# A change to a kernel

A Trainium2 kernel in raw Bass. Each change is traced through the code before it is run; then its result is given, and at the end why.

## The inputs

From the reference program:

~~~python
kernel_name = 'mk_metaformer_d1_conv_nchw128_3f357b'
~~~

The reference program's inputs, by name, type and shape:

~~~text
x: float32 [64, 128, 28, 28]
L0_conv_th_w: float32 [32, 128]
L0_conv_th_s: float32 [32]
L0_conv_th_b: float32 [32]
L0_conv_ph_w: float32 [32, 128]
L0_conv_ph_s: float32 [32]
L0_conv_ph_b: float32 [32]
L0_conv_ggs_w: float32 [196, 1568]
L0_conv_ggs_s: float32 [196]
L0_conv_ggs_b: float32 [196]
L0_conv_gxs_w: float32 [32, 128]
L0_conv_gxs_s: float32 [32]
L0_conv_gxs_b: float32 [32]
L0_conv_ws1_w: float32 [49, 197]
L0_conv_ws1_s: float32 [49]
L0_conv_ws1_b: float32 [49]
L0_conv_ws2_w: float32 [1, 49]
L0_conv_ws2_s: float32 [1]
L0_conv_ws2_b: float32 [1]
L0_conv_thc_w: float32 [196, 784]
L0_conv_thc_s: float32 [196]
L0_conv_thc_b: float32 [196]
L0_conv_phc_w: float32 [196, 784]
L0_conv_phc_s: float32 [196]
L0_conv_phc_b: float32 [196]
L0_conv_ggc_w: float32 [32, 256]
L0_conv_ggc_s: float32 [32]
L0_conv_ggc_b: float32 [32]
L0_conv_gxc_w: float32 [196, 784]
L0_conv_gxc_s: float32 [196]
L0_conv_gxc_b: float32 [196]
L0_conv_wc1_w: float32 [8, 33]
L0_conv_wc1_s: float32 [8]
L0_conv_wc1_b: float32 [8]
L0_conv_wc2_w: float32 [1, 8]
L0_conv_wc2_s: float32 [1]
L0_conv_wc2_b: float32 [1]
L0_ffn_router_w: float32 [128, 8]
L0_ffn_router_b: float32 [8]
L0_ffn_expert_w: float32 [8, 128, 128]
L0_ffn_expert_b: float32 [8, 128]
~~~

## The kernel

This version passes the check below. Parts that the changes do not touch are left out, as marked.

~~~python
from contextlib import ExitStack
import concourse.bass as bass
from concourse import mybir
ALU = mybir.AluOpType
ACT = mybir.ActivationFunctionType
F32 = mybir.dt.float32
F32R = mybir.dt.float32r
BF16 = mybir.dt.bfloat16
AX_X = mybir.AxisListType.X
BATCH, C, HH, WW = 64, 128, 28, 28
S = HH * WW
T, NT = 112, 7
IC, IS = C // 4, S // 4
DS, DC = (1 + IS) // 4, (1 + IC) // 4
E = 8
# ... lines 16 to 21 stand in the diff
MT = 5
EPS1, EPS2 = 1e-6, 1e-5
# ... lines 24 to 75 left out
TILES = -(-PAIR * S // 128)
FLAT = ((0, 3), (3, 6), (6, 9), (9, TILES))
HALF = E // 2
RING = 4
STAT, ROUTE = 6, 17
DEPTH = 6
PER = dict(x_tok_filled=4, scale_filled=4, tp_filled=2, gx_filled=2, tp_tok_filled=2, mix_filled=1, joint_filled=8,
# ... lines 83 to 85 left out
           slogit_read=1, chan_ready=3, gram_ready=2, jc_ready=1, clogit_read=1, x2_ready=4, stats2_ready=4,
           centred_ready=4, logit_ready=1, rlogit_read=1, out_ready=4,
           tp_hi_ready=2, tp_lo_ready=2, mix_hi_ready=1, mix_lo_ready=1,
           stat1=STAT, stat2=STAT, stats1_ready=1, rstd1_ready=1, rstd2_ready=1,
           mean2_ready=1, std2_ready=1, shift_ready=1, xh_ready=4, xl_ready=4,
           szlogit_ready=1, sexp_ready=1, x1_ready=2, x1_hi_ready=2, x1_lo_ready=2,
           hc_ready=1, clogit_filled=1, czlogit_ready=1, cexp_ready=1, cgate=2, sgate=3, rgap_ready=1, rexp_ready=1,
           gatev_ready=1, route=ROUTE, stats1_read=2,
           low_filled=TILES, high_filled=TILES, low_gated=TILES, high_gated=TILES,
           half_sum=TILES, token_ready=TILES)
def cols(q):
    return slice(QUART[q][0] * T, QUART[q][1] * T)
def metaformer_kernel(nc, a, out):
    with ExitStack() as ctx:
        def sb(name, shape, dt=F32):
            return ctx.enter_context(nc.sbuf_tensor(name, shape, dt))
        sems = {}
        def sem(name):
            if name not in sems:
                sems[name] = ctx.enter_context(nc.semaphore(name))
            return sems[name]
        rot = [ctx.enter_context(nc.psum_tensor(f"rot{i}", [128, 512], F32)) for i in range(NB)]
        low = [ctx.enter_context(nc.psum_tensor(f"low{i}", [128, 512], F32)) for i in range(2)]
        high = [ctx.enter_context(nc.psum_tensor(f"high{i}", [128, 512], F32)) for i in range(2)]
        ident = sb("ident", [128, 128])
# ... lines 111 to 113 left out
        wggs = sb("wggs", [T, NT, 2 * IS])
        bggs = sb("bggs", [128, 2])
# ... lines 116 to 124 stand in the diff
        wwc1 = sb("wwc1", [PAIR * IC, IC])
        wwc1g = sb("wwc1g", [128, 3, IC])
        bwc1 = sb("bwc1", [PAIR * IC, 1])
        wwc2 = sb("wwc2", [PAIR * IC, PAIR])
# ... lines 129 to 133 left out
        mhalf = sb("mhalf", [128, 2 * NT])
        xin = sb("xin", [C, PAIR, S])
        x2 = [sb(f"x2_{p}", [C, PAIR, S]) for p in range(2)]
# ... lines 137 to 149 stand in the diff
        std2 = sb("std2", [128, TILES])
        shift = sb("shift", [128, TILES])
        y_ch = sb("y_ch", [C, PAIR, S])
        tp = sb("tp", [128, S])
        tp_h = sb("tp_h", [128, S], F32R)
        tp_l = sb("tp_l", [128, S], F32R)
        tp_tok = sb("tp_tok", [T, NT, 128])
        mix = sb("mix", [128, IS])
        mix_h = sb("mix_h", [128, IS], F32R)
        mix_l = sb("mix_l", [128, IS], F32R)
# ... lines 160 to 172 stand in the diff
        hc = sb("hc", [PAIR * IC, C])
        cz = sb("cz", [C, 4, PAIR])
        cg = sb("cg", [C, PAIR])
# ... lines 176 to 179 left out
        first = sb("first", [128, TILES, E])
        second = sb("second", [128, TILES, E])
        mx = sb("mx", [128, 8, TILES])
        gv = [sb(f"gv{p}", [128, TILES, E]) for p in range(2)]
# ... lines 184 to 192 stand in the diff
        def opening(k, p, back):
            return isinstance(k, int) and 2 * k + p == back
        def par(p, back):
# ... lines 196 to 201 stand in the diff
            eng.wait_ge(sem(name), k * (2 * PER[name]) + ((p - back) * PER[name] + n))
        def rows(i):
            return min(128, PAIR * S - 128 * i)
        def span(f):
            return slice(128 * FLAT[f][0], min(128 * FLAT[f][1], PAIR * S))
        def flat(v):
            return v[:, :, :].rearrange("p b s -> p (b s)")
# ... lines 209 to 214 left out
        def bank(use, k, p, back):
            return rot[((2 * k + p - back + USES[INDEX[use]][1]) * NU + INDEX[use]) % NB]
# ... lines 217 to 230 left out
        rawc_all = [x2[0][:, 0, :], x2[0][:, 1, :], x2[1][:, 0, :], x2[1][:, 1, :], cen[:, 0, :]]
        raw_ggs = [otok[0:98, :, :].rearrange("p i c -> p (i c)")[:, 0:2 * S],
                   tok[1][0:98, :, :, :].rearrange("p j b c -> p (j b c)")[:, 0:2 * S]]
        scrap = cen[:, 1, :]
        room = part[:, :, :, :].rearrange("p r e c -> p (r e c)")
        spare = chan[:, :, :, :].rearrange("p m b c -> p (m b c)")
        raw_w3 = spare[0:3 * IC, 0:C]
        raw_s3 = scrap[0:3 * IC, 0:1]
        mean_w3 = scrap[0:3 * IC, 80:81]
        raw_sggs = scrap[0:98, 1:3]
# ... lines 241 to 247 stand in the diff
        raw_wc1 = scrap[0:DC, 16:17 + IC]
        pad_wc1 = spare[0:DC, 7 * C:10 * C].rearrange("p (t c) -> p t c", t=3)
        raw_swc1 = scrap[0:DC, 12:13]
        raw_sbc = scrap[:, 13:15]
# ... lines 252 to 261 left out
        small = [
# ... lines 263 to 270 left out
            (raw_ws1[:, :], a["ws1_w"]), (raw_sws1[:, :], col(a["ws1_s"])), (bws1[0:DS, :], col(a["ws1_b"])),
# ... lines 272 to 278 stand in the diff
            (raw_eb, a["expert_b"].rearrange("(o e) c -> o (e c)", o=1)),
# ... lines 280 to 293 left out
        for m, r, w, lo, hi in stack:
# ... lines 295 to 297 left out
        spaces = low + high
# ... lines 299 to 302 left out
        def _(sp):
# ... lines 304 to 309 left out
            def step(sp, k, p, ahead=False):
                def turn(back):
                    return 2 * k + p - back
# ... lines 313 to 317 left out
                def load_residual(back):
                    if live(k, p, back):
                        o = par(p, back)
                        if live(k, p, back + 2):
                            sp.wait_ge(sem(f"stored{o}"), (k + (p - back - o) // 2) * (16 * PAIR))
                        else:
                            sp.wait_ge(sem("wide_filled"), 2 * MT)
                        load_x(sp, x2[o], "x2_loaded", k, p, back)
                def store(b, back):
                    if live(k, p, back):
                        need(sp, "out_ready", k, p, (3, 4)[b], back)
                        img = (2 * k + (p - back)) * PAIR + b
                        sp.dma_start(o_dram[bass.ds(img, 1)].rearrange("b c s -> c b s"), x2[par(p, back)][:, b:b + 1, :])\
                          .then_inc(sem(f"stored{par(p, back)}"), 16)
                def row_out(name, src, back):
# ... lines 333 to 343 stand in the diff
                def rstd_in(back):
# ... lines 345 to 358 stand in the diff
                    return
# ... lines 360 to 368 left out
            for dst, src in wide[12:]:
                sp.dma_start(dst, src).then_inc(sem("wide_loaded"), 16)
            for dst, src in expert:
                sp.dma_start(dst, src).then_inc(sem("expert_loaded"), 16)
            steps(sp, step)
            for p in range(2):
                sp.wait_ge(sem(f"stored{p}"), 16 * PAIR * UNITS // 2)
        @block.gpsimd
        def _(pool):
            nc.gpsimd.memset(cen[:, 0, :], 0.0).then_inc(sem("zeroed"), 1)
# ... lines 379 to 381 left out
            nc.gpsimd.memset(wws2[:, :], 0.0).then_inc(sem("zeroed"), 1)
# ... lines 383 to 386 left out
            pool.wait_ge(sem("cleared"), 1)
# ... lines 388 to 393 stand in the diff
                                    base=0, pattern=[[-1, 128]], channel_multiplier=1).then_inc(sem("ident_ready"), 1)
            def step(pool, k, p, ahead=False):
# ... lines 396 to 402 stand in the diff
                        need(pool, "mean2_ready", k, p, 1, back)
                        nc.gpsimd.tensor_tensor(rstd2[:, :], var2[:, :], mhalf[:, 0:TILES], ALU.pow)\
                            .then_inc(sem("rstd2_ready"), 1)
                        need(pool, "rstd2_ready", k, p, 1, back)
                        nc.gpsimd.tensor_tensor(std2[:, :], var2[:, :], rstd2[:, :], ALU.mult).then_inc(sem("std2_ready"), 1)
# ... lines 408 to 410 left out
                def tp_low(q, back):
                    if live(k, p, back):
                        need(pool, "tp_hi_ready", k, p, q + 1, back)
                        need(pool, "joint_filled", k, p, 4 * q + 4, back + 1)
                        nc.gpsimd.tensor_tensor(tp_l[:, cols(q)], tp[:, cols(q)], tp_h[:, cols(q)].bitcast(F32),
                                                ALU.subtract).then_inc(sem("tp_lo_ready"), 1)
                def x_low(f, back):
                    if live(k, p, back):
# ... lines 419 to 422 left out
                        nc.gpsimd.tensor_tensor(flat(xl[o])[:, span(f)], flat(cen)[:, span(f)],
                                                flat(xh[o])[:, span(f)].bitcast(F32), ALU.subtract)\
                            .then_inc(sem("xl_ready"), 1)
# ... lines 426 to 435 stand in the diff
                        need(pool, "high_gated", k, p, i + 1, back)
# ... lines 437 to 472 left out
        def _(act):
            act.wait_ge(sem("zeroed"), 7)
            for dst, src in big:
                act.dma_start(dst, src).then_inc(sem("wide_loaded"), 16)
            def space_weights():
                for i in range(2 * NT):
# ... lines 479 to 482 left out
                    nc.scalar.copy(wggs[:, j, IS + 98 * m:IS + 98 * m + 98], half[0:T, 98:196])\
                        .then_inc(sem("space_read"), 1)
            def wide_weights(m):
# ... lines 486 to 493 stand in the diff
            def step(act, k, p, ahead=False):
                def width(q):
                    return (QUART[q][1] - QUART[q][0]) * T
                def x_tokens(b, q, back):
                    if live(k, p, back) and (ahead or not opening(k, p, back)):
                        if (b, q) == (0, 0):
# ... lines 500 to 506 stand in the diff
                        if q == 0:
# ... lines 508 to 511 left out
                def gx(q, back):
                    if live(k, p, back):
                        need(act, "gx_filled", k, p, q + 1, back)
                        for b in range(2):
                            rows = slice(96 - 32 * b, 128 - 32 * b)
# ... lines 517 to 519 left out
                def tp_tokens(q, back):
                    if live(k, p, back):
                        need(act, "tp_tok_filled", k, p, q + 1, back)
                        j0, jn = QUART[q]
                        src = bank(f"tp_tok{q}", k, p, back)[0:T, 0:(jn - j0) * 128].rearrange("p (j c) -> p j c", c=128)
                        nc.scalar.copy(tp_tok[:, j0:jn, :], src).then_inc(sem("tp_tok_ready"), 1)
# ... lines 526 to 529 left out
                def mix_copy(back):
                    if live(k, p, back):
                        need(act, "mix_lo_ready", k, p, 1, back + 1)
                        need(act, "mix_filled", k, p, 1, back)
                        nc.scalar.copy(mix[:, :], bank("mix", k, p, back)[:, 0:IS]).then_inc(sem("mix_ready"), 1)
                def mix_high(back):
                    if live(k, p, back):
                        need(act, "mix_ready", k, p, 1, back)
                        nc.scalar.copy(mix_h[:, :], mix[:, :]).then_inc(sem("mix_hi_ready"), 1)
                def joint(q, m, b, back):
                    if live(k, p, back):
                        need(act, "joint_filled", k, p, 4 * q + 2 * m + b + 1, back)
                        rows = (128, TAIL)[m]
                        nc.scalar.activation((j1, j2)[m][0:rows, b, cols(q)], bank(f"joint{b}{q}{m}", k, p, back)[0:rows, 0:width(q)],
                                             ACT.Relu, bias=bggs[0:rows, m:m + 1]).then_inc(sem("joint_ready"), 1)
# ... lines 545 to 549 left out
                def rstd_copy(back):
                    if live(k, p, back) and (ahead or not opening(k, p, back)):
# ... lines 552 to 558 stand in the diff
                            act.wait_ge(sem("shift_row_out"), 16 * (2 * k + p - back))
                        need(act, "shift_row_filled", k, p, 1, back)
                        nc.scalar.copy(shift_row[:, :], bank("shift_row", k, p, back)[0:TILES, 0:128]).then_inc(sem("shift_row_ready"), 1)
# ... lines 562 to 568 stand in the diff
                        nc.scalar.activation(se[:, :], sz[:, :], ACT.Exp).then_inc(sem("sexp_ready"), 1)
                def x1_high(g, back):
# ... lines 571 to 577 stand in the diff
                        src = bank(f"chan{g}", k, p, back)
                        for m in range(2 * g, min(2 * g + 2, MT)):
                            last = nc.scalar.activation(chan[:, m, :, :], src[:, 256 * (m % 2):256 * (m % 2) + 256]
# ... lines 581 to 615 left out
                def gate_low(i, back):
                    if live(k, p, back):
                        turn, n = count_of(k, p, back, i), rows(i)
# ... lines 619 to 623 left out
                        for e in range(HALF):
                            last = nc.scalar.activation(part[0:n, turn % RING, e, :], low[turn % 2][0:n, e * C:(e + 1) * C], ACT.Copy,
                                                        scale=gv[par(p, back)][0:n, i, e:e + 1])
# ... lines 627 to 707 left out
        def _(pe):
            pe.wait_ge(sem("ident_ready"), 2)
# ... lines 710 to 727 left out
            def wide_weights(m):
                pe.wait_ge(sem("wide_scaled"), m + 1)
                for q, (j0, j1_) in enumerate(QUART):
# ... lines 731 to 733 left out
                    else:
                        pe.wait_ge(sem("wch_ready"), n - 3)
# ... lines 736 to 743 stand in the diff
                pe.wait_ge(sem("wch_ready"), 7)
                pe.wait_ge(sem("wcl_ready"), 7)
                t = spaces[25 % 4]
# ... lines 747 to 752 left out
            def expert_weights():
                pe.wait_ge(sem("cleared"), 4)
                pe.wait_ge(sem("expert_loaded"), 16 * len(expert))
                pe.wait_ge(sem("wch_ready"), 2 * MT)
                pe.wait_ge(sem("wcl_ready"), 2 * MT)
# ... lines 758 to 768 left out
            def step(pe, k, p, ahead=False):
                def width(q):
# ... lines 771 to 789 stand in the diff
                        o = par(p, back)
                        if (b, q) == (0, 0):
                            pe.wait_ge(sem("x_loaded"), 16 * (2 * k + p - back + 1))
                        free(pe, f"x_tok{b}{q}", k, p)
                        to_tokens(f"x_tok{b}{q}", xin, b, q, back).then_inc(sem("x_tok_filled"), 1)
                def rstd_turn(back):
# ... lines 796 to 802 stand in the diff
                        free(pe, f"tp{q}", k, p)
# ... lines 804 to 837 left out
                def joint(q, m, back):
                    if live(k, p, back):
                        lo, hi = ((0, 128), (128, IS))[m]
                        for n, (wts, src) in enumerate(((mix_h, tp_h), (mix_l, tp_h), (mix_h, tp_l))):
                            for b in range(2):
                                use = f"joint{b}{q}{m}"
                                rows = slice(64 * b, 64 * b + 64)
# ... lines 845 to 857 left out
                def hidden(q, back):
                    if live(k, p, back):
                        use = f"hid{q}"
# ... lines 861 to 863 left out
                        for b in range(2):
                            dst = bank(use, k, p, back)[64 * b:64 * b + 64, 0:width(q)]
# ... lines 866 to 868 left out
                def space_logit(back):
                    if live(k, p, back):
# ... lines 871 to 887 stand in the diff
                    rows = slice(m * 128, (m + 1) * 128)
# ... lines 889 to 895 stand in the diff
                def channel_low(m, back):
                    dst = bank(f"chan{m // 2}", k, p, back)[:, 256 * (m % 2):256 * (m % 2) + 256]
                    rows = slice(m * 128, (m + 1) * 128)
# ... lines 899 to 908 stand in the diff
                            pe.wait_ge(sem("wch_ready"), 2 * MT)
                            pe.wait_ge(sem("wcl_ready"), 2 * MT)
# ... lines 911 to 924 left out
                def gram_first(back):
                    if live(k, p, back):
                        free(pe, "gram", k, p)
                        need(pe, "chan_ready", k, p, 2, back)
                        for b in range(2):
                            dst = bank("gram", k, p, back)[:, 128 * b:128 * b + 128]
# ... lines 931 to 987 left out
                        nc.tensor.transpose(bank("shift_row", k, p, back)[0:TILES, 0:128], shift[:, :], ident[:, :])\
# ... lines 989 to 1142 left out
        def _(dve):
# ... lines 1144 to 1191 left out
            def wide_weights(m):
                for q, (j0, j1_) in enumerate(QUART):
# ... lines 1194 to 1202 stand in the diff
                nc.vector.tensor_copy(wggc[:, :, :], t[:, 0:64].rearrange("p (i c) -> p i c", i=2))
                for b in range(PAIR):
                    nc.vector.tensor_copy(wwc1[b * IC:(b + 1) * IC, 0:DC], t[0:IC, 64:64 + DC])
# ... lines 1206 to 1218 left out
            def step(dve, k, p, ahead=False):
                count = [0]
                def width(q):
                    return (QUART[q][1] - QUART[q][0]) * T
# ... lines 1223 to 1226 left out
                def moments(st, mean, var, eps, name, ready, back):
# ... lines 1228 to 1231 left out
                    nc.vector.tensor_tensor(t[0], me, mo, ALU.subtract).then_inc(sem(name), 1)
# ... lines 1233 to 1249 left out
                def moments1(back):
                    if live(k, p, back) and (ahead or not opening(k, p, back)):
                        need(dve, "stats1_read", k, p, 2, back)
                        need(dve, "rstd1_ready", k, p, 1, back + 1)
# ... lines 1254 to 1260 stand in the diff
                    if live(k, p, back):
                        need(dve, "mix_hi_ready", k, p, 1, back)
                        nc.vector.tensor_tensor(mix_l[:, :], mix[:, :], mix_h[:, :].bitcast(F32), ALU.subtract)\
                            .then_inc(sem("mix_lo_ready"), 1)
# ... lines 1265 to 1271 stand in the diff
                        nc.vector.tensor_scalar(dst[:, :, 6], src[:, 0:PAIR, 3, 1], sbs[:, 0:1], sbs[:, 1:2],
                                                ALU.mult, ALU.add).then_inc(sem("slogit_read"), 1)
                        need(dve, "slogit_read", k, p, 1, back)
                        nc.vector.tensor_scalar(sz[:, :], sp1[:, :], 85.0, None, ALU.min).then_inc(sem("szlogit_ready"), 1)
                def space_gain(back):
                    if live(k, p, back):
                        need(dve, "sexp_ready", k, p, 1, back)
                        nc.vector.tensor_scalar(sp1[:, :], se[:, :], 1.0, None, ALU.add).then_inc(sem("sgate"), 1)
                        need(dve, "sgate", k, p, 1, back)
                        nc.vector.reciprocal(sz[:, :], sp1[:, :]).then_inc(sem("sgate"), 1)
                        need(dve, "sgate", k, p, 2, back)
                        need(dve, "rstd1_ready", k, p, 1, back)
                        nc.vector.tensor_tensor(gain[:, :], sz[:, :], rstd1[par(p, back)][:, :], ALU.mult)\
                            .then_inc(sem("sgate"), 1)
# ... lines 1286 to 1292 stand in the diff
                        lo, hi = QUART[g]
                        nc.vector.tensor_tensor(tok[third(k, p, back)][:, lo:hi, :, :], tok[third(k, p, back)][:, lo:hi, :, :], spread_tokens(mean1[o], lo, hi),
                                                ALU.subtract).then_inc(sem("x_centred"), 1)
                def x1_tokens(g, back):
                    if live(k, p, back):
                        o = par(p, back)
                        lo, hi = QUART[g]
                        need(dve, "x_centred", k, p, g + 1, back)
                        nc.vector.tensor_tensor(tok[third(k, p, back)][:, lo:hi, :, :], tok[third(k, p, back)][:, lo:hi, :, :], spread_tokens(gain, lo, hi),
                                                ALU.mult).then_inc(sem("x1_ready"), 1)
                def channel_logit(back):
                    if live(k, p, back):
                        need(dve, "clogit_filled", k, p, 1, back)
                        nc.vector.tensor_scalar(cz[:, 0, :], bank("hc", k, p, back)[:, 256:258], sbc[:, 0:1], sbc[:, 1:2],
                                                ALU.mult, ALU.add).then_inc(sem("clogit_read"), 1)
# ... lines 1308 to 1310 left out
                def channel_gate(back):
                    if live(k, p, back):
# ... lines 1313 to 1315 left out
                        nc.vector.reciprocal(cg[:, :], cz[:, 3, :]).then_inc(sem("cgate"), 1)
                        need(dve, "cgate", k, p, 2, back)
                def residual(b, q, back):
                    if live(k, p, back):
                        o = par(p, back)
# ... lines 1321 to 1328 stand in the diff
                        need(dve, "x2_tok_filled", k, p, f + 1, back)
                        for i in range(*FLAT[f]):
                            last = nc.vector.bn_stats(st2[0:rows(i), i, :],
# ... lines 1332 to 1337 left out
                def centre(f, back):
                    if live(k, p, back):
                        dve.wait_ge(sem("shift_spread"), 16 * (2 * k + p - back + 1))
                        own = flat(cen)[:, span(f)]
# ... lines 1342 to 1347 left out
                def line(v):
# ... lines 1349 to 1354 left out
                def route_first(back):
                    if live(k, p, back):
                        count[0] = 0
                        need(dve, "rlogit_filled", k, p, 1, back)
                        src = bank("rlogit", k, p, back)
# ... lines 1360 to 1395 left out
                def gate_high(i, back):
                    if live(k, p, back):
                        turn, n = count_of(k, p, back, i), rows(i)
# ... lines 1399 to 1402 left out
                        for e in range(HALF):
                            own = part[0:n, turn % RING, e, :]
# ... lines 1405 to 1408 left out
                def finish(f, back):
                    if live(k, p, back):
                        need(dve, "fin_filled", k, p, f + 1, back)
                        cols_f = span(f)
                        dst = flat(x2[par(p, back)])[:, cols_f]
# ... lines 1414 to 1505 left out
~~~

## The check

Each version is built for the chip and then run in the instruction-level simulator with its race detector on. The run must end, and the outputs must be finite and agree with the reference within bounds. A version can fail by a data race, a semaphore race, a deadlock, NaN or inf, wrong values, a read of memory that it has not written, or a refusal by the build. The simulator fills memory that was never written with NaN and refuses most reads of bytes that still belong to an earlier tile. The race detector takes semaphore waits and drains, with what follows from them, as order. Queue order serves between TensorE's matmuls and transposes, except in the row-tile case below; on another engine it does not order a compute instruction's write after an earlier compute instruction's read, whatever the distance. It also counts as data races, when nothing orders them, two engines on one PSUM bank and 32-partition quadrant, reads included; two matmuls from different row tiles of one tiling mode into one bank and quadrant; and two Pool instructions in which different Q7 cores both read or both write the same 16 partitions, the cores being counted from each operand's start partition. A wait on an engine's compute instruction covers its earlier compute instructions. Most reads of SBUF or PSUM bytes last written under another tensor's name are refused, padding included.

## Change 1, to the kernel above

~~~diff
--- before.py
+++ after.py
@@ -16,6 +16,8 @@
 PAIR = 2
 UNITS = BATCH // PAIR
 QUART = ((0, 4), (4, 7))
+WHOLE = S // 128
+REST = S - 128
 TAIL = IS - C
 GX3, GX4 = C - TAIL, C - TAIL
 GX5 = IS - GX3 - GX4
@@ -116,9 +118,11 @@
         wws1 = sb("wws1", [128, 2, 64])
         bws1 = sb("bws1", [128, 1])
         wws2 = sb("wws2", [128, IC])
-        sbs = sb("sbs", [T, 2])
-        wch = sb("wch", [T, NT, MT * 128], F32R)
-        wcl = sb("wcl", [T, NT, MT * 128], F32R)
+        sbs = sb("sbs", [128, 2])
+        wch = sb("wch", [128, WHOLE, MT * 128], F32R)
+        wcl = sb("wcl", [128, WHOLE, MT * 128], F32R)
+        wrest = sb("wrest", [128, MT * 128], F32R)
+        valid = sb("valid", [128, 1])
         bc = sb("bc", [128, MT])
         wggc = sb("wggc", [C, 2, IC])
         bggc = sb("bggc", [PAIR * IC, 1])
@@ -137,13 +141,13 @@
         cen = sb("cen", [C, PAIR, S])
         xh = [sb(f"xh{p}", [C, PAIR, S], F32R) for p in range(2)]
         xl = [sb(f"xl{p}", [C, PAIR, S], F32R) for p in range(2)]
-        st1 = sb("st1", [T, 2 * NT, 6])
+        st1 = sb("st1", [128, 2 * NT, 6])
         st2 = sb("st2", [128, TILES, 6])
         sm = sb("sm", [128, 5, 2 * NT])
-        tok = [sb(f"tok{r}", [T, NT, PAIR, C]) for r in range(3)]
-        mean1 = [sb(f"mean1_{p}", [T, 2 * NT]) for p in range(2)]
-        var1 = sb("var1", [T, 2 * NT])
-        rstd1 = [sb(f"rstd1_{p}", [T, 2 * NT]) for p in range(2)]
+        tok = [sb(f"tok{r}", [128, NT, PAIR, C]) for r in range(3)]
+        mean1 = [sb(f"mean1_{p}", [128, 2 * NT]) for p in range(2)]
+        var1 = sb("var1", [128, 2 * NT])
+        rstd1 = [sb(f"rstd1_{p}", [128, 2 * NT]) for p in range(2)]
         mean2 = sb("mean2", [128, TILES])
         var2 = sb("var2", [128, TILES])
         rstd2 = sb("rstd2", [128, TILES])
@@ -160,13 +164,13 @@
         j1 = sb("j1", [128, PAIR, S])
         j2 = sb("j2", [128, PAIR, S])
         hid = sb("hid", [128, S])
-        sl = sb("sl", [128, 2 * T])
-        sz = sb("sz", [T, 2 * NT])
-        se = sb("se", [T, 2 * NT])
-        sp1 = sb("sp1", [T, 2 * NT])
-        gain = sb("gain", [T, 2 * NT])
-        x1h = sb("x1h", [T, NT, PAIR, C], F32R)
-        x1l = sb("x1l", [T, NT, PAIR, C], F32R)
+        sl = sb("sl", [128, 256])
+        sz = sb("sz", [128, 2 * NT])
+        se = sb("se", [128, 2 * NT])
+        sp1 = sb("sp1", [128, 2 * NT])
+        gain = sb("gain", [128, 2 * NT])
+        x1h = sb("x1h", [128, NT, PAIR, C], F32R)
+        x1l = sb("x1l", [128, WHOLE, PAIR, C], F32R)
         chan = sb("chan", [128, MT, PAIR, C])
         gram = sb("gram", [C, 2, PAIR, C])
         jc = sb("jc", [PAIR * IC, C])
@@ -184,9 +188,9 @@
         part = sb("part", [128, RING, HALF, C])
         otok = sb("otok", [128, TILES, C])
         both_rows = sb("both_rows", [64, 128])
-        rstd_row, shift_row = both_rows[0:2 * NT, 0:T], both_rows[32:32 + TILES, :]
+        rstd_row, shift_row = both_rows[0:2 * NT, :], both_rows[32:32 + TILES, :]
         rows_dram = {name: nc.dram_tensor(f"{name}_rows", (2, n, w), F32, kind="Internal").ap()
-                     for name, n, w in (("rstd", 2 * NT, T), ("shift", TILES, 128),)}
+                     for name, n, w in (("rstd", 2 * NT, 128), ("shift", TILES, 128),)}
         block = ctx.enter_context(nc.Block())
         def live(k, p, back):
             return not isinstance(k, int) or 0 <= 2 * k + p - back < UNITS
@@ -196,6 +200,12 @@
             return (p - back) % 2
         def third(k, p, back):
             return (2 * k + p - back) % 3
+        def cut(q):
+            return slice(512 * q, min(512 * q + 512, S))
+        def tokens(v, j):
+            if j < WHOLE:
+                return v[:, 128 * j:128 * j + 128]
+            return v[:, REST:S]
         def need(eng, name, k, p, n, back):
             if isinstance(k, int) and 2 * k + p - back < 0:
                 return
@@ -241,7 +251,7 @@
         raw_ws1 = spare[0:DS, C:C + 1 + IS]
         pad_ws1 = spare[0:DS, 3 * C:5 * C]
         raw_sws1 = scrap[0:DS, 3:4]
-        raw_sbs = scrap[0:T, 4:6]
+        raw_sbs = scrap[:, 4:6]
         raw_sc = scrap[:, 6:6 + MT]
         raw_ggc = spare[0:IC, 5 * C:7 * C]
         raw_sggc = scrap[0:IC, 11:12]
@@ -272,7 +282,7 @@
             (bws1[64:64 + DS, :], col(a["ws1_b"])),
             (wws2[0:DS, 0:1], a["ws2_w"].rearrange("o n -> n o")),
             (wws2[64:64 + DS, 1:2], a["ws2_w"].rearrange("o n -> n o")),
-            (raw_sbs[:, 0:1], a["ws2_s"].partition_broadcast(T)), (raw_sbs[:, 1:2], a["ws2_b"].partition_broadcast(T)),
+            (raw_sbs[:, 0:1], a["ws2_s"].partition_broadcast(128)), (raw_sbs[:, 1:2], a["ws2_b"].partition_broadcast(128)),
         ]
         expert = [
             (raw_we, a["expert_w"].rearrange("e d c -> d e c")),
@@ -333,11 +343,6 @@
                     if live(k, p, back):
                         need(sp, f"{name}_row_ready", k, p, 1, back)
                         sp.dma_start(rows_dram[name][turn(back) % 2], src[:, :]).then_inc(sem(f"{name}_row_out"), 16)
-                def row_in(name, dst, back):
-                    if live(k, p, back):
-                        sp.wait_ge(sem(f"{name}_row_out"), 16 * (turn(back) + 1))
-                        sp.dma_start(dst, rows_dram[name][turn(back) % 2].rearrange("i t -> (i t)")[0:PAIR * S].partition_broadcast(128))\
-                          .then_inc(sem(f"{name}_spread"), 16)
                 def rstd_out(back):
                     if ahead or not opening(k, p, back):
                         row_out("rstd", rstd_row, back)
@@ -345,14 +350,22 @@
                     if live(k, p, back) and (ahead or not opening(k, p, back)):
                         need(sp, "tp_filled", k, p, 2, back + 1)
                         need(sp, "gx_filled", k, p, 2, back + 1)
-                        row_in("rstd", y_ch[:, :, :].rearrange("p b s -> p (b s)"), back)
+                        sp.wait_ge(sem("rstd_row_out"), 16 * (turn(back) + 1))
+                        line = rows_dram["rstd"][turn(back) % 2].rearrange("(b j) t -> b (j t)", b=PAIR)
+                        full = 128 * WHOLE
+                        sp.dma_start(y_ch[:, :, 0:full], line[:, 0:full].partition_broadcast(128))\
+                          .then_inc(sem("rstd_spread"), 16)
+                        sp.dma_start(y_ch[:, :, full:S], line[:, 2 * full - REST:full + 128].partition_broadcast(128))\
+                          .then_inc(sem("rstd_spread"), 16)
                 def shift_out(back):
                     row_out("shift", shift_row, back)
                 def shift_in(back):
                     if live(k, p, back):
                         need(sp, "xl_ready", k, p, 4, back + 1)
                         need(sp, "logit_filled", k, p, 1, back + 1)
-                        row_in("shift", cen[:, :, :].rearrange("p b s -> p (b s)"), back)
+                        sp.wait_ge(sem("shift_row_out"), 16 * (turn(back) + 1))
+                        sp.dma_start(flat(cen), rows_dram["shift"][turn(back) % 2].rearrange("i t -> (i t)")[0:PAIR * S].partition_broadcast(128))\
+                          .then_inc(sem("shift_spread"), 16)
                 if ahead:
                     rstd_out(1)
                     rstd_in(1)
@@ -388,6 +401,11 @@
             nc.gpsimd.memset(avg[:, :], 1.0 / C).then_inc(sem("cleared"), 1)
             nc.gpsimd.memset(neg_avg[:, :], -1.0 / C).then_inc(sem("cleared"), 1)
             nc.gpsimd.memset(mhalf[:, :], -0.5).then_inc(sem("cleared"), 1)
+            nc.gpsimd.memset(valid[:, :], 0.0).then_inc(sem("valid_set"), 1)
+            pool.wait_ge(sem("valid_set"), 1)
+            nc.gpsimd.memset(valid[96:128, :], 1.0).then_inc(sem("valid_set"), 1)
+            pool.wait_ge(sem("valid_set"), 2)
+            nc.gpsimd.memset(valid[96:112, :], 0.0).then_inc(sem("valid_set"), 1)
             nc.gpsimd.memset(ident[:, :], 0.0).then_inc(sem("ident_ready"), 1)
             pool.wait_ge(sem("ident_ready"), 1)
             nc.gpsimd.affine_select(out=ident[:, :], in_=ident[:, :], compare_op=ALU.not_equal, fill=1.0,
@@ -396,7 +414,7 @@
                 def inverse_std1(back):
                     if live(k, p, back) and (ahead or not opening(k, p, back)):
                         need(pool, "stats1_ready", k, p, 1, back)
-                        nc.gpsimd.tensor_tensor(rstd1[par(p, back)][:, :], var1[:, :], mhalf[0:T, :], ALU.pow)\
+                        nc.gpsimd.tensor_tensor(rstd1[par(p, back)][:, :], var1[:, :], mhalf[:, :], ALU.pow)\
                             .then_inc(sem("rstd1_ready"), 1)
                 def inverse_std2(back):
                     if live(k, p, back):
@@ -426,10 +444,14 @@
                 def x1_low(g, back):
                     if live(k, p, back):
                         lo, hi = QUART[g]
+                        own = tok[third(k, p, back)]
                         need(pool, "x1_hi_ready", k, p, g + 1, back)
-                        nc.gpsimd.tensor_tensor(x1l[:, lo:hi, :, :], tok[third(k, p, back)][:, lo:hi, :, :],
-                                                x1h[:, lo:hi, :, :].bitcast(F32), ALU.subtract)\
-                            .then_inc(sem("x1_lo_ready"), 1)
+                        last = nc.gpsimd.tensor_tensor(x1l[:, lo:min(hi, WHOLE), :, :], own[:, lo:min(hi, WHOLE), :, :],
+                                                       x1h[:, lo:min(hi, WHOLE), :, :].bitcast(F32), ALU.subtract)
+                        if hi > WHOLE:
+                            last = nc.gpsimd.tensor_tensor(x1h[32:64, WHOLE, :, :], own[96:128, WHOLE, :, :],
+                                                           x1h[96:128, WHOLE, :, :].bitcast(F32), ALU.subtract)
+                        last.then_inc(sem("x1_lo_ready"), 1)
                 def add_token(i, back):
                     if live(k, p, back):
                         slot, n = count_of(k, p, back, i) % RING, rows(i)
@@ -486,8 +508,16 @@
                 for q, (j0, j1_) in enumerate(QUART):
                     n = 2 * m + q
                     act.wait_ge(sem("wide_filled"), n + 1)
-                    src = spaces[(15 + n) % 4][0:T, 0:(j1_ - j0) * 128].rearrange("p (j c) -> p j c", c=128)
-                    nc.scalar.copy(wch[:, j0:j1_, m * 128:(m + 1) * 128], src).then_inc(sem("wch_ready"), 1)
+                    j1_ = min(j1_, WHOLE)
+                    dst = slice(m * 128, (m + 1) * 128)
+                    src = spaces[(15 + n) % 4][:, 0:(j1_ - j0) * 128].rearrange("p (j c) -> p j c", c=128)
+                    last = nc.scalar.copy(wch[:, j0:j1_, dst], src)
+                    if q == 1:
+                        act.wait_ge(sem("valid_set"), 3)
+                        rest = spaces[(15 + n) % 4][:, 256:384]
+                        nc.scalar.activation(wrest[64:128, dst], rest[64:128, :], ACT.Copy, scale=valid[64:128, 0:1])
+                        last = nc.scalar.activation(wrest[32:64, dst], rest[96:128, :], ACT.Copy, scale=valid[96:128, 0:1])
+                    last.then_inc(sem("wch_ready"), 1)
             def expert_weights():
                 act.wait_ge(sem("we_centred"), 2)
                 nc.scalar.copy(weh[:, :, :], raw_we).then_inc(sem("weh_ready"), 1)
@@ -500,7 +530,7 @@
                             need(act, "x1_ch_filled", k, p, 4, back + 3)
                         need(act, "x_tok_filled", k, p, 2 * b + q + 1, back)
                         j0, jn = QUART[q]
-                        src = bank(f"x_tok{b}{q}", k, p, back)[0:T, 0:(jn - j0) * C].rearrange("p (j c) -> p j c", c=C)
+                        src = bank(f"x_tok{b}{q}", k, p, back)[:, 0:(jn - j0) * C].rearrange("p (j c) -> p j c", c=C)
                         nc.scalar.copy(tok[third(k, p, back)][:, j0:jn, b, :], src).then_inc(sem("xt_ready"), 1)
                 def theta_phi(q, back):
                     if live(k, p, back):
@@ -552,7 +582,7 @@
                         if live(k, p, back + 1):
                             act.wait_ge(sem("rstd_row_out"), 16 * (2 * k + p - back))
                         need(act, "rstd_row_filled", k, p, 1, back)
-                        nc.scalar.copy(rstd_row[:, :], bank("rstd_row", k, p, back)[0:2 * NT, 0:T]).then_inc(sem("rstd_row_ready"), 1)
+                        nc.scalar.copy(rstd_row[:, :], bank("rstd_row", k, p, back)[0:2 * NT, 0:128]).then_inc(sem("rstd_row_ready"), 1)
                 def shift_copy(back):
                     if live(k, p, back):
                         if live(k, p, back + 1):
@@ -562,7 +592,7 @@
                 def space_copy(back):
                     if live(k, p, back):
                         need(act, "slogit_filled", k, p, 1, back)
-                        nc.scalar.copy(sl[:, :], bank("slogit", k, p, back)[:, 0:2 * T]).then_inc(sem("slogit_copied"), 1)
+                        nc.scalar.copy(sl[:, :], bank("slogit", k, p, back)[:, 0:256]).then_inc(sem("slogit_copied"), 1)
                 def space_exp(back):
                     if live(k, p, back):
                         need(act, "szlogit_ready", k, p, 1, back)
@@ -571,7 +601,10 @@
                     if live(k, p, back):
                         lo, hi = QUART[g]
                         need(act, "x1_ready", k, p, g + 1, back)
-                        nc.scalar.copy(x1h[:, lo:hi, :, :], tok[third(k, p, back)][:, lo:hi, :, :]).then_inc(sem("x1_hi_ready"), 1)
+                        last = nc.scalar.copy(x1h[:, lo:hi, :, :], tok[third(k, p, back)][:, lo:hi, :, :])
+                        if hi > WHOLE:
+                            last = nc.scalar.copy(x1h[0:32, WHOLE, :, :], tok[third(k, p, back)][96:128, WHOLE, :, :])
+                        last.then_inc(sem("x1_hi_ready"), 1)
                 def channels(g, back):
                     if live(k, p, back):
                         need(act, "chan_filled", k, p, g + 1, back)
@@ -736,8 +769,7 @@
                         pe.wait_ge(sem("wcl_ready"), n - 3)
                     t = spaces[(15 + n) % 4]
                     for j in range(j0, j1_):
-                        last = nc.tensor.transpose(t[0:T, (j - j0) * 128:(j - j0 + 1) * 128],
-                                                   rawc_all[m][:, j * T:(j + 1) * T], ident[:, :])
+                        last = nc.tensor.transpose(t[:, (j - j0) * 128:(j - j0 + 1) * 128], tokens(rawc_all[m], j), ident[:, :])
                     last.then_inc(sem("wide_filled"), 1)
             def late_weights():
                 pe.wait_ge(sem("wide_scaled"), MT + 1)
@@ -771,19 +803,15 @@
                     return (QUART[q][1] - QUART[q][0]) * T
                 def to_tokens(use, src, b, q, back):
                     for j in range(*QUART[q]):
-                        last = nc.tensor.transpose(bank(use, k, p, back)[0:T, (j - QUART[q][0]) * C:][:, 0:C],
-                                                   src[:, b, j * T:(j + 1) * T], ident[:, :])
+                        last = nc.tensor.transpose(bank(use, k, p, back)[:, (j - QUART[q][0]) * C:][:, 0:C],
+                                                   tokens(src[:, b, :], j), ident[:, :])
                     return last
                 def to_channels(use, src, b, q, back):
-                    for j in range(*QUART[q]):
-                        last = nc.tensor.transpose(bank(use, k, p, back)[:, (j - QUART[q][0]) * T:][:, 0:T],
-                                                   src[:, j, b, :], ident[0:T, 0:T])
-                    return last
-                def spread(use, src, b, q, back):
-                    for j in range(*QUART[q]):
-                        i = NT * b + j
-                        last = nc.tensor.transpose(bank(use, k, p, back)[:, (j - QUART[q][0]) * T:][:, 0:T],
-                                                   src[:, i:i + 1].to_broadcast([T, 128]), ident[0:T, 0:T])
+                    dst = bank(use, k, p, back)
+                    if q == 1:
+                        nc.tensor.transpose(dst[:, S - 544:S - 512], src[96:128, WHOLE, b, :], ident[96:128, 96:128])
+                    for j in range(QUART[q][0], min(QUART[q][1], WHOLE)):
+                        last = nc.tensor.transpose(dst[:, (j - QUART[q][0]) * 128:][:, 0:128], src[:, j, b, :], ident[:, :])
                     return last
                 def x_tokens(b, q, back):
                     if live(k, p, back) and (ahead or not opening(k, p, back)):
@@ -796,7 +824,7 @@
                     if live(k, p, back) and (ahead or not opening(k, p, back)):
                         free(pe, "rstd_row", k, p)
                         need(pe, "rstd1_ready", k, p, 1, back)
-                        nc.tensor.transpose(bank("rstd_row", k, p, back)[0:2 * NT, 0:T], rstd1[par(p, back)][:, :], ident[0:T, 0:T])\
+                        nc.tensor.transpose(bank("rstd_row", k, p, back)[0:2 * NT, 0:128], rstd1[par(p, back)][:, :], ident[:, :])\
                             .then_inc(sem("rstd_row_filled"), 1)
                 def theta_phi(q, back):
                     if live(k, p, back):
@@ -871,17 +899,17 @@
                         free(pe, "slogit", k, p)
                         need(pe, "hid_ready", k, p, 2, back)
                         for g in range(4):
-                            lo = min(2 * g, NT - 2) * T
-                            last = nc.tensor.matmul(bank("slogit", k, p, back)[32 * g:32 * g + 32, 0:2 * T], wws2[:, :],
-                                                    hid[:, lo:lo + 2 * T], start=True, stop=True)
+                            lo = min(256 * g, S - 256)
+                            last = nc.tensor.matmul(bank("slogit", k, p, back)[32 * g:32 * g + 32, 0:256], wws2[:, :],
+                                                    hid[:, lo:lo + 256], start=True, stop=True)
                         last.then_inc(sem("slogit_filled"), 1)
                 def space_turn(back):
                     if live(k, p, back):
                         free(pe, "sturn", k, p)
                         need(pe, "slogit_copied", k, p, 1, back)
                         for t in range(2):
-                            last = nc.tensor.transpose(bank("sturn", k, p, back)[0:T, 128 * t:128 * t + 128],
-                                                       sl[:, t * T:(t + 1) * T], ident[:, :])
+                            last = nc.tensor.transpose(bank("sturn", k, p, back)[:, 128 * t:128 * t + 128],
+                                                       sl[:, 128 * t:128 * t + 128], ident[:, :])
                         last.then_inc(sem("sturn_filled"), 1)
                 def channel_high(m, back):
                     dst = bank(f"chan{m // 2}", k, p, back)[:, 256 * (m % 2):256 * (m % 2) + 256]
@@ -889,7 +917,7 @@
                     for g, (lo, hi) in enumerate(QUART):
                         if m == 0:
                             need(pe, "x1_hi_ready", k, p, g + 1, back)
-                        for j in range(lo, hi):
+                        for j in range(lo, min(hi, WHOLE)):
                             hi_x = x1h[:, j, :, :].rearrange("p b c -> p (b c)")
                             nc.tensor.matmul(dst, wch[:, j, rows], hi_x, start=(j == 0), stop=False)
                             nc.tensor.matmul(dst, wcl[:, j, rows], hi_x, start=False, stop=False)
@@ -899,10 +927,11 @@
                     for g, (lo, hi) in enumerate(QUART):
                         if m == 0:
                             need(pe, "x1_lo_ready", k, p, g + 1, back)
-                        for j in range(lo, hi):
-                            last = nc.tensor.matmul(dst, wch[:, j, rows], x1l[:, j, :, :].rearrange("p b c -> p (b c)"),
-                                                    start=False, stop=(j == NT - 1))
-                    return last
+                        for j in range(lo, min(hi, WHOLE)):
+                            nc.tensor.matmul(dst, wch[:, j, rows], x1l[:, j, :, :].rearrange("p b c -> p (b c)"),
+                                             start=False, stop=False)
+                    return nc.tensor.matmul(dst, wrest[:, rows], x1h[:, WHOLE, :, :].rearrange("p b c -> p (b c)"),
+                                            start=False, stop=True)
                 def channels0_high(back):
                     if live(k, p, back):
                         if opening(k, p, back):
@@ -1194,9 +1223,14 @@
                     n = 2 * m + q
                     dve.wait_ge(sem("wch_ready"), n + 1)
                     dst = slice(m * 128, (m + 1) * 128)
-                    src = spaces[(15 + n) % 4][0:T, 0:(j1_ - j0) * 128].rearrange("p (j c) -> p j c", c=128)
-                    nc.vector.tensor_tensor(wcl[:, j0:j1_, dst], src, wch[:, j0:j1_, dst].bitcast(F32), ALU.subtract)\
-                        .then_inc(sem("wcl_ready"), 1)
+                    j1_ = min(j1_, WHOLE)
+                    src = spaces[(15 + n) % 4][:, 0:(j1_ - j0) * 128].rearrange("p (j c) -> p j c", c=128)
+                    last = nc.vector.tensor_tensor(wcl[:, j0:j1_, dst], src, wch[:, j0:j1_, dst].bitcast(F32), ALU.subtract)
+                    if q == 1:
+                        last = nc.vector.scalar_tensor_tensor(
+                            out=wrest[0:32, dst], in0=spaces[(15 + n) % 4][96:128, 256:384], scalar=valid[96:128, 0:1],
+                            in1=wrest[96:128, dst].bitcast(F32), op0=ALU.mult, op1=ALU.subtract)
+                    last.then_inc(sem("wcl_ready"), 1)
             def late_weights():
                 dve.wait_ge(sem("late_filled"), 1)
                 t = spaces[25 % 4]
@@ -1254,7 +1288,7 @@
                         moments(st1, mean1[par(p, back)], var1, EPS1, "stat1", "stats1_ready", back)
                 def normalise(b, q, back):
                     if live(k, p, back):
-                        dve.wait_ge(sem("rstd_spread"), 16 * (2 * k + p - back + 1))
+                        dve.wait_ge(sem("rstd_spread"), 32 * (2 * k + p - back + 1))
                         own = y_ch[:, b, cols(q)]
                         nc.vector.tensor_tensor(own, own, xin[:, b, cols(q)], ALU.mult).then_inc(sem("y_ch_ready"), 1)
                 def mix_low(back):
@@ -1265,7 +1299,7 @@
                 def space_logit(back):
                     if live(k, p, back):
                         need(dve, "sturn_filled", k, p, 1, back)
-                        src = bank("sturn", k, p, back)[0:T, 0:256].rearrange("p (t g r) -> p r g t", t=2, r=IC)
+                        src = bank("sturn", k, p, back)[:, 0:256].rearrange("p (t g r) -> p r g t", t=2, r=IC)
                         dst = sp1[:, :].rearrange("p (b j) -> p b j", b=PAIR)
                         nc.vector.tensor_scalar(dst[:, :, 0:6].rearrange("p b (g t) -> p b g t", t=2), src[:, 0:PAIR, 0:3, :],
                                                 sbs[:, 0:1], sbs[:, 1:2], ALU.mult, ALU.add)
@@ -1286,7 +1320,7 @@
                         need(dve, "sgate", k, p, 3, back)
                 def spread_tokens(v, lo, hi):
                     return v[:, :].rearrange("p (b j) -> p j b", b=PAIR)[:, lo:hi, :].unsqueeze(3)\
-                                  .to_broadcast([T, hi - lo, PAIR, C])
+                                  .to_broadcast([128, hi - lo, PAIR, C])
                 def centre_tokens(g, back):
                     if live(k, p, back):
                         o = par(p, back)
@@ -1321,8 +1355,8 @@
                         if (b, q) == (0, 0):
                             dve.wait_ge(sem("x2_loaded"), 16 * (2 * k + p - back + 1))
                         need(dve, "x1_ch_filled", k, p, 2 * b + q + 1, back)
-                        nc.vector.scalar_tensor_tensor(out=x2[o][:, b, cols(q)], in0=bank(f"x1_ch{b}{q}", k, p, back)[:, 0:width(q)],
-                                                       scalar=cg[:, b:b + 1], in1=x2[o][:, b, cols(q)],
+                        nc.vector.scalar_tensor_tensor(out=x2[o][:, b, cut(q)], in0=bank(f"x1_ch{b}{q}", k, p, back)[:, 0:cut(q).stop - cut(q).start],
+                                                       scalar=cg[:, b:b + 1], in1=x2[o][:, b, cut(q)],
                                                        op0=ALU.mult, op1=ALU.add).then_inc(sem("x2_ready"), 1)
                 def stats2(f, back):
                     if live(k, p, back):
~~~

### Trace

1. The hunks, in order.
- Constants: `WHOLE` = 784 // 128 = 6, `REST` = 656.
- `sbs`, `wch`, `wcl`, `st1`, `tok`, `mean1`, `var1`, `rstd1`, `sz`, `se`, `sp1`, `gain`, `x1h`, `x1l` go to 128 partitions; `wch`, `wcl`, `x1l` hold 6 tiles; new `wrest`, `valid`.
- `rstd_row` and its DRAM rows become 128 wide.
- Helpers `cut`, `tokens`; tile 6 covers tokens 656..783.
- `raw_sbs` loaded on 128 partitions.
- SP: `row_in` inlined; `rstd_in` issues two DMAs on `rstd_spread`.
- Pool: three memsets of `valid` on `valid_set`; `mhalf[:, :]`; `x1_low` adds a write to `x1h[32:64, 6]`.
- ACT: `wide_weights` writes `wrest[64:128]` and `wrest[32:64]`; wider copies; `x1_high` adds a copy into `x1h[0:32, 6]`.
- PE: 128-wide transposes; `to_channels` adds a 32-row transpose; `spread` removed; `slogit` and `sturn` 256 wide; `channel_low` ends on a `wrest` matmul.
- DVE: `wide_weights` writes `wrest[0:32]`; `normalise` waits for 32 per unit; `residual` uses `cut`.

2. Space. Per partition, `wch` and `wcl` each lose 2560 bytes, `wrest` adds 2560, `x1l` loses 1024, `sl` gains 128. The total falls. In PSUM the widest use is 4 × 128 = 512 columns, one bank.

3. `valid`. The waits on `valid_set` at 1 and 2 chain the memsets: zero everywhere, one on 96..127, zero on 96..111. Ones remain on 112..127, which are tokens 768..783 of tile 6. ACT waits for 3; DVE inherits that through `wch_ready`. Both slices start at partition 96, a quadrant start.

4. The packed matmul `wrest.T @ x1h[:, 6]`. Rows 0..31: `wrest` = valid·w − high, `x1h` = high x of tokens 752..783, giving low·high. Rows 32..63: valid·high w against low x from Pool. Rows 64..95: `valid` is zero, against tokens 720..751. Rows 96..127: valid·high w against high x. All 128 rows of both operands are written under their own names, and the three products match the full tiles. DVE reads `wrest[96:128]` after `wch_ready` n + 1, which sits on ACT's last instruction and covers the earlier one. The SBUF input and the pointer scalar both start at partition 96.

5. `rstd_in`. `line` is [2, 7 × 128 = 896]. The second DMA reads `2*768 - 656` = 880 to 896. Column 880 is tile 6, position 112, token 768. Sixteen columns land in `y_ch[:, :, 768:784]`. Each unit adds 32: units 0, 15, 31 wait for 32, 512, 1024. The next pair is issued only after `tp_filled` and `gx_filled` of the earlier unit; that these follow `normalise` rests on PE lines left out. `shift_in` repeats the removed `row_in` with its wait.

6. `slogit`. `lo` = 0, 256, 512, 528. DVE takes g = 0..2, t = 0, 1 as tiles 0..5, tokens 0..767. For tile 6 it takes g = 3, t = 1: 528 + 128 = 656 to 783, equal to `tokens(v, 6)`. The indices agree.

7. ACT `x1_high`, g = 1. The first copy writes `x1h[:, 4:7]`, which includes `x1h[0:32, 6]`. The second copy writes `x1h[0:32, 6]` again:
`last = nc.scalar.copy(x1h[0:32, WHOLE, :, :], tok[...][96:128, WHOLE, :, :])`.
No wait stands between the two, and the first no longer carries an increment. Is a write after a write on ScalarE ordered by the queue? The check counts semaphore waits and drains as order, grants queue order to TensorE, and for other engines names only the write after a read as unordered. The Trainium skill, "PSUM — Partial Sum Buffer", calls ScalarE's queue strict FIFO, which is issue order; on completion order of two overlapping writes the Trainium skill does not say. This pair is a likely data race, present in every unit, with no line that closes it.

8. Pool `x1_low`, g = 1. The first instruction touches tiles 4 and 5 only. The second reads `own[96:128, 6]` and `x1h[96:128, 6]` and writes `x1h[32:64, 6]`, after `x1_hi_ready` 2, so both ACT writes precede it. No wait separates the two Pool instructions. The check flags different Q7 cores reading or writing the same 16 partitions, with cores counted from each operand's start partition. First instruction: operands start at 0, so partitions 96..111 are read by core 6, 112..127 by core 7, and partitions 32..47 are written by core 2. Second: inputs start at 96, so partitions 96..111 are read by core 0; the output starts at 32, so 32..47 are written by core 0. Cores 6 and 0 both read partitions 96..111, cores 2 and 0 both write 32..47, unordered. The rule speaks of partitions, not bytes. This is a data race under the check, from unit 0 on.

9. PE reads of `x1h[:, 6]`. The `wrest` matmul follows `x1_lo_ready` 2 for m = 0, which sits on the second Pool instruction. `channel_high` stops at j = 5, so it never reads tile 6 early. That edge holds.

10. PE `to_channels`, q = 1. The extra transpose takes `src[96:128, 6, b, :]`, 32 rows from partition 96, and writes columns 240..271 on all 128 partitions: tokens 752..783, at 512 + 240. Then j = 4, 5 write columns 0..127 and 128..255. Columns 240..255 are written twice with equal values, tokens 752..767. `cut(1)` = 512..784 reads 272 columns, all written. Is the pair ordered? The first is a row tile at 96, the others use the full array, into the same bank and quadrants, with no wait. The check withdraws queue order only in its row-tile case, and that rule names tiles of one tiling mode; here the modes differ, 32 rows against 128. The Trainium skill, "TensorE: Matmul & The Clock Gate", states that matmuls start and end in program order. The overlap is an unlikely race, later in the unit than steps 7 and 8.

11. `residual`. `x2_ready` still counts 4 per unit; b = 1, q = 0 now covers columns 0..511 where it covered 0..447, so flat ranges become ready no later in count. The lines of `stats2` are partly left out. The lines of `stats1` are left out too, so the 128-partition fill of `st1` cannot be traced.

12. `spread` is deleted; any remaining caller would sit in lines left out. `mhalf` is [128, 14], matching `var1`.

13. Weighing. Shapes, indices and semaphore counts agree in steps 3 to 6, and no printed operand is illegal for its engine. The overlapping ACT writes of step 7 come first and are likely to be flagged. The Pool pair of step 8 follows in the same unit and fits the stated core rule on every schedule. The transpose of step 10 is a later possibility. All three are of one kind, so the forecast is a data race, on `x1h` in the first unit.

Verdict before the run: it fails with a data race (chance of passing: 14 in 100).

### Result

The version failed with a data race.

~~~text
RaceCondition: Serialization hazard (Pool instruction with Q7 core 0 writing SBUF partitions 96-111 then Pool instruction with Q7 core 6 writing SBUF partitions 96-111): the earlier instruction is Pool instruction #18 and engine Pool is only synchronized with Pool instructions through #17 when the current instruction issues; two Q7 cores both reading, or both writing, the same 16 SBUF partitions at the same time can corrupt data and hang the Pool engine (seen on trn2 hardware). Make the Pool engine wait for the earlier instruction's completion before it issues the current one.
Earlier instruction:
I-828 :  PL Memset wait:S[valid_set]>=2 out=[dt.float32@valid_set+96:[[1, 16], [1, 1]]] mode=Const constant=0  update:S[valid_set]++1
Current instruction:
I-829 :  PL Memset out=[dt.float32@ident_set:[[128, 128], [1, 128]]] mode=Const constant=0  update:S[ident_ready]++1
~~~

## Trying a fix

The message pairs Pool #18, the memset of `valid[96:112, :]`, with the next one, of `ident`. Counted from start partition 96, core 0 writes 96-111; from 0, core 6 does. The third `valid_set` increment has no Pool wait behind it, so Pool is synchronized only through #17. Change 1 set this off by placing that memset before `ident`. A Pool wait for 3 is needed. `x1_low` has the same slip: its tile-6 subtraction starts at 96 and 32, its neighbours at 0, so waits belong before and after it; the wait before needs its own semaphore. An unordered overlap is mended too: ACT's two writes of `x1h[0:32, 6]` become disjoint copies; and the 32-row transpose in `to_channels`, which overlaps full-array ones, becomes a full-array one.

~~~diff
--- before.py
+++ after.py
@@ -91,5 +91,5 @@
            stat1=STAT, stat2=STAT, stats1_ready=1, rstd1_ready=1, rstd2_ready=1,
            mean2_ready=1, std2_ready=1, shift_ready=1, xh_ready=4, xl_ready=4,
-           szlogit_ready=1, sexp_ready=1, x1_ready=2, x1_hi_ready=2, x1_lo_ready=2,
+           szlogit_ready=1, sexp_ready=1, x1_ready=2, x1_hi_ready=2, x1_lo_ready=2, x1_lo_whole=1,
            hc_ready=1, clogit_filled=1, czlogit_ready=1, cexp_ready=1, cgate=2, sgate=3, rgap_ready=1, rexp_ready=1,
            gatev_ready=1, route=ROUTE, stats1_read=2,
@@ -407,4 +407,5 @@
             pool.wait_ge(sem("valid_set"), 2)
             nc.gpsimd.memset(valid[96:112, :], 0.0).then_inc(sem("valid_set"), 1)
+            pool.wait_ge(sem("valid_set"), 3)
             nc.gpsimd.memset(ident[:, :], 0.0).then_inc(sem("ident_ready"), 1)
             pool.wait_ge(sem("ident_ready"), 1)
@@ -450,7 +451,11 @@
                                                        x1h[:, lo:min(hi, WHOLE), :, :].bitcast(F32), ALU.subtract)
                         if hi > WHOLE:
+                            last.then_inc(sem("x1_lo_whole"), 1)
+                            need(pool, "x1_lo_whole", k, p, 1, back)
                             last = nc.gpsimd.tensor_tensor(x1h[32:64, WHOLE, :, :], own[96:128, WHOLE, :, :],
                                                            x1h[96:128, WHOLE, :, :].bitcast(F32), ALU.subtract)
                         last.then_inc(sem("x1_lo_ready"), 1)
+                        if hi > WHOLE:
+                            need(pool, "x1_lo_ready", k, p, g + 1, back)
                 def add_token(i, back):
                     if live(k, p, back):
@@ -602,6 +607,7 @@
                         lo, hi = QUART[g]
                         need(act, "x1_ready", k, p, g + 1, back)
-                        last = nc.scalar.copy(x1h[:, lo:hi, :, :], tok[third(k, p, back)][:, lo:hi, :, :])
+                        last = nc.scalar.copy(x1h[:, lo:min(hi, WHOLE), :, :], tok[third(k, p, back)][:, lo:min(hi, WHOLE), :, :])
                         if hi > WHOLE:
+                            nc.scalar.copy(x1h[64:128, WHOLE, :, :], tok[third(k, p, back)][64:128, WHOLE, :, :])
                             last = nc.scalar.copy(x1h[0:32, WHOLE, :, :], tok[third(k, p, back)][96:128, WHOLE, :, :])
                         last.then_inc(sem("x1_hi_ready"), 1)
@@ -810,5 +816,5 @@
                     dst = bank(use, k, p, back)
                     if q == 1:
-                        nc.tensor.transpose(dst[:, S - 544:S - 512], src[96:128, WHOLE, b, :], ident[96:128, 96:128])
+                        nc.tensor.transpose(dst[:, S - 640:S - 512], src[:, WHOLE, b, :], ident[:, :])
                     for j in range(QUART[q][0], min(QUART[q][1], WHOLE)):
                         last = nc.tensor.transpose(dst[:, (j - QUART[q][0]) * 128:][:, 0:128], src[:, j, b, :], ident[:, :])
~~~

Every Pool instruction whose operands start at 96 or 32 is now separated by completed waits from its neighbours of other core numbering. The waits concern Pool's own earlier work, so they cannot deadlock. `x1h[:, 6]` stays fully written: 0..31 and 64..127 by ACT, 32..63 by Pool. The wider transpose covers columns 144..271, inside the bank. One semaphore is added. The main risk is a left-out guard that now comes too early for the new reads. Chance of passing: 77 in 100.

The patched version passed the check.

The run confirms that the patched version is free of the reported race; it was not run on a chip. The wait for 3 cures that fault. The `x1_low` waits, the disjoint ACT copies and the wider transpose were not tested alone, so the run proves none of them necessary. By the rule of the check the wait between the two subtractions of `x1_low` is needed. Whether left-out Pool lines already gave the order that the wait after them gives is not shown. The patch gives up overlap between Pool instructions of different core numbering, and the change's 32-row transpose, now 128 rows.

## Why change 1 failed

The rule that decides comes from the check and the message: Q7 cores count from each operand's start partition, and two instructions in which different cores both read, or both write, the same 16 partitions need a completion wait or an explicit drain between them. Before the change, the memset of `ident` followed that of `mhalf[:, :]`, which also starts at 0, so each partition kept one core.

The message reports corruption and hangs on trn2.

The trace in hindsight. The outcome was reached through the wrong pair. Step 8 applied the deciding core rule, but to `x1_low`. Step 3 checked the waits among the three `valid` memsets and never looked at the `ident` memset after the last one.

Step 13 is false in "The overlapping ACT writes of step 7 come first" and "on `x1h` in the first unit": the first race reported lies on Pool in setup, before any unit.

The failing run stopped before steps 7, 8 and 10 could be tested, and the patched version rewrites all three places. The pair of step 8 fits the check's rule as it is printed; that of step 10 falls outside its row-tile case, which names tiles of one tiling mode. Steps 5, 11 and 12 rested on left-out lines.

To carry over. When a change adds or moves a Pool instruction, or changes where one of its operands starts, count the Q7 cores from each operand's start partition. Compare with every earlier or later Pool instruction that no completion wait separates from it, even on other tensors. Where different cores both read or both write the same 16 partitions, a wait that covers the earlier instruction's completion, or an explicit drain, has to stand between the two; a wait on a later Pool compute instruction covers it too.
